# A change to a kernel

A Trainium2 kernel in raw Bass. Each change is traced through the code before it is run; then its result is given, and at the end why.

## The inputs

From the reference program:

~~~python
kernel_name = 'mk_sandwich_d2_jaxref_r8_72d48a'
~~~

The reference program's inputs, by name, type and shape:

~~~text
L0_attn_x: float32 [8, 512, 128]
L0_attn_ln1_w: float32 [6, 128]
L0_attn_ln1_b: float32 [6, 128]
L0_attn_wq: float32 [6, 128, 128]
L0_attn_wk: float32 [6, 128, 128]
L0_attn_wv: float32 [6, 128, 128]
L0_attn_wo: float32 [6, 128, 128]
L0_attn_bo: float32 [6, 128]
L0_attn_ln2_w: float32 [6, 128]
L0_attn_ln2_b: float32 [6, 128]
L0_attn_w1: float32 [6, 128, 512]
L0_attn_w2: float32 [6, 512, 128]
L0_ffn_W_fc: float32 [512, 128]
L0_ffn_W_proj: float32 [128, 512]
L1_attn_Win: float32 [128, 128]
L1_attn_bin_: float32 [128]
L1_attn_A_log: float32 [128, 64]
L1_attn_B: float32 [128, 64]
L1_attn_C: float32 [128, 64]
L1_attn_Dp: float32 [128]
L1_attn_dt: float32 [128]
L1_attn_Wout: float32 [128, 128]
L1_attn_bout: float32 [128]
L1_ffn_W_r: float32 [128, 128]
L1_ffn_W_k: float32 [128, 128]
L1_ffn_W_v: float32 [128, 128]
L1_ffn_mu_r: float32 [128]
L1_ffn_mu_k: float32 [128]
~~~

## The kernel

This version passes the check below. Parts that the changes do not touch are left out, as marked.

~~~python
import numpy as np
import concourse.bass as bass
from concourse import mybir
from contextlib import ExitStack
FP32 = mybir.dt.float32
F32R = mybir.dt.float32r
BF16 = mybir.dt.bfloat16
ALU = mybir.AluOpType
ACT = mybir.ActivationFunctionType
AX = mybir.AxisListType
P = 128
BATCH = 8
SEQ = 512
TILES = SEQ // P
LAYERS = 6
HEADS = 8
DH = P // HEADS
FB = 4
STATES = 64
BINS = 2 * SEQ // P
GROUP = 4
PAIRS = P // 2
EPS = 1e-5
LEAK = 0.01
BETA = 0.9
STEPS = 5
ITEMS = LAYERS * BATCH
def some(value):
    return not isinstance(value, int) or value > 0
def alone(eng, passed, value):
    if not isinstance(value, int):
        eng.sem_inc(passed, 1)
SHARED = [
# ... lines 34 to 64 left out
def seq(t, b):
    return t[:, bass.ds(b * SEQ, SEQ)]
def tile(t, b, j):
    return t[:, bass.ds(b * SEQ + j * P, P)]
# ... lines 69 to 96 left out
    last = (LAYERS - 1) % 2
# ... lines 98 to 100 left out
def live(n):
    if not isinstance(n, int):
        return True, True, True
    return n < ITEMS, 1 <= n <= ITEMS, 2 <= n <= ITEMS + 1
# ... lines 105 to 128 left out
def build(nc, x, qkv, wo, w1, w2, lnc, bo, fcT, proj, winT, woutT, alog, bmat, cmat, dtr, dp, bins_,
          bouts, wrT, wkT, wvT, mu, ident, cent, hmask, iota, fwd, fwdx, inv, out):
    ctx = ExitStack()
    with ctx:
        def sb(name, shape, dt=FP32):
            return ctx.enter_context(nc.sbuf_tensor(name, [P, *shape] if len(shape) == 1 else shape, dt))
        def sem(name):
            return ctx.enter_context(nc.semaphore(name))
        X = sb("X", [BATCH * SEQ])
        XI = sb("XI", [BATCH * SEQ])
        ID = sb("ID", [P])
        CENT = sb("CENT", [P])
        HMASK = sb("HMASK", [P])
        IOTA = sb("IOTA", [P])
        EIGHTH = sb("EIGHTH", [1, P])
        MHALF = sb("MHALF", [2 * TILES])
        IDB = sb("IDB", [P], BF16)
        QKV = [sb(f"QKV{s}", [3 * P]) for s in range(2)]
        WO = [sb(f"WO{s}", [P]) for s in range(2)]
        W1 = [sb(f"W1{s}", [FB * P]) for s in range(2)]
        W2 = [sb(f"W2{s}", [FB * P]) for s in range(2)]
        LNC = [sb(f"LNC{s}", [4]) for s in range(2)]
        BO = [sb(f"BO{s}", [1, P]) for s in range(2)]
        QKH = [sb(f"QKH{s}", [2 * P], F32R) for s in range(2)]
        QKL = [sb(f"QKL{s}", [2 * P], F32R) for s in range(2)]
        WV = [sb(f"WV{s}", [P]) for s in range(2)]
        W1H = [sb(f"W1H{s}", [FB * P], F32R) for s in range(2)]
        W1L = [sb(f"W1L{s}", [FB * P], F32R) for s in range(2)]
        BIAS = [sb(f"BIAS{s}", [2 + FB]) for s in range(2)]
        BM = [sb(f"BM{s}", [P]) for s in range(2)]
        LNP = [sb(f"LNP{i}", [P]) for i in range(2)]
        MBV = sb("MBV", [P])
        STATS, JOIN, RSTD = sb("STATS", [P, 2 * TILES, 6]), sb("JOIN", [P, 6, 2 * TILES]), sb("RSTD", [2 * TILES])
        ST1, MV1, VE1, R1 = sb("ST1", [24]), sb("MV1", [8]), sb("VE1", [4]), sb("R1", [4])
        ST2, MV2, VE2, R2 = sb("ST2", [24]), sb("MV2", [8]), sb("VE2", [4]), sb("R2", [4])
        XR = sb("XR", [SEQ])
        XTF = sb("XTF", [SEQ])
        XTH, XTL = sb("XTH", [SEQ], F32R), sb("XTL", [SEQ], F32R)
        QF, QB = sb("QF", [SEQ]), sb("QB", [SEQ])
        QMX, QSM, QRC = sb("QMX", [32]), sb("QSM", [32]), sb("QRC", [32])
        QS = sb("QS", [SEQ])
        NKM, KSM, KRC = sb("NKM", [1]), sb("KSM", [1]), sb("KRC", [1])
        EK, EKT = sb("EK", [SEQ]), sb("EKT", [SEQ])
        GT, CT, MM = sb("GT", [P]), sb("CT", [P]), sb("MM", [P])
        NM1, ST3, MV3, VE3, R3, NM3 = sb("NM1", [4]), sb("ST3", [24]), sb("MV3", [8]), sb("VE3", [4]), sb("R3", [4]), sb("NM3", [4])
        ST4, MV4, VE4, R4, NM2 = sb("ST4", [24]), sb("MV4", [8]), sb("VE4", [4]), sb("R4", [4]), sb("NM2", [4])
        STX, MVX = sb("STX", [BATCH * TILES * 6]), sb("MVX", [BATCH * TILES * 2])
        VEX, RX = sb("VEX", [BATCH * TILES]), sb("RX", [BATCH * TILES])
        XR2 = sb("XR2", [SEQ])
        X2H, X2L = sb("X2H", [SEQ], F32R), sb("X2L", [SEQ], F32R)
        HA = [sb(f"HA{i}", [SEQ]) for i in range(2)]
        HL = [sb(f"HL{i}", [SEQ]) for i in range(2)]
        FCT = sb("FCT", [FB * P])
        FCH, FCL = sb("FCH", [FB * P], F32R), sb("FCL", [FB * P], F32R)
        PROJ = sb("PROJ", [FB * P])
        SPK = [sb(f"SPK{i}", [SEQ], BF16) for i in range(STEPS)]
        YM, ACC, MEM = sb("YM", [SEQ]), sb("ACC", [SEQ]), sb("MEM", [SEQ])
        SH = sb("SH", [1 + SEQ])
        FWD = sb("FWD", [TILES * BINS * P])
        FWDX = sb("FWDX", [TILES * 2 * P])
        INV = sb("INV", [BINS * SEQ])
        BIG = sb("BIG", [PAIRS * P])
        E2 = BIG
        UALL = BIG[:, 0:BATCH * SEQ]
        YF = BIG[:, BATCH * SEQ:BATCH * SEQ + BINS * SEQ]
        ALOG, BMAT, CMAT, DTR = (sb(n, [PAIRS]) for n in ("ALOG", "BMAT", "CMAT", "DTR"))
        LA, CDB = sb("LA", [PAIRS]), sb("CDB", [PAIRS])
        E1 = sb("E1", [PAIRS * TILES])
        CE1 = sb("CE1", [PAIRS * 2 * TILES])
        DP = sb("DP", [1, P])
        KTM = sb("KTM", [TILES * P])
        KRE, KIM, KRE2 = sb("KRE", [TILES * P]), sb("KIM", [TILES * P]), sb("KRE2", [P])
        WINT, WOUTT, BIN, BOUT = (sb(n, [P]) for n in ("WINT", "WOUTT", "BIN", "BOUT"))
        WINC = sb("WINC", [P])
        WRT, WKT, WVT, MU = sb("WRT", [P]), sb("WKT", [P]), sb("WVT", [P]), sb("MU", [2])
        PS = [ctx.enter_context(nc.psum_tensor(f"PS{i}", [P, SEQ], FP32)) for i in range(8)]
        pXT, pQ, pK, pX2, pH, pY, pW = PS[0], PS[1], PS[2], PS[3], PS[4:6], PS[6], PS[7]
# ... lines 206 to 220 left out
        at = starts
# ... lines 222 to 267 left out
        W_LOADS = 6 * 16
        SSM_LOADS = 6 * 16
        LATE_LOADS = 13 * 16
        @block.tensor
        def _(pe):
            def mm(o, l, r, start=True, stop=True):
                return nc.tensor.matmul(o, l, r, start=start, stop=stop, skip_group_check=True)
            def split3(o, lh, ll, rh, rl):
                mm(o, ll, rh, True, False)
                mm(o, lh, rl, False, False)
                return mm(o, lh, rh, False, True)
            def transposes(o, i):
                for j in range(TILES):
                    last = nc.tensor.transpose(o[:, j * P:(j + 1) * P], i[:, j * P:(j + 1) * P], ID[:, :])
                return last
            def prepare(l, slot, times, part):
                if part == 0:
                    pe.wait_ge(s["w_in"][slot], times * W_LOADS)
                    pe.wait_ge(s["lnp"], l + 1)
                    if some(l):
                        pe.wait_ge(s["bm_out"], l)
                    mm(pW[:, 0:3 * P], LNP[0][:, :], QKV[slot][:, :]).then_inc(s["wqkv_ps"], 1)
                if part == 1:
                    pe.wait_ge(s["wqkv_out"], 2 * (l + 1))
                    mm(pW[:, :], LNP[1][:, :], W1[slot][:, :]).then_inc(s["w1_ps"], 1)
                if part == 2:
                    pe.wait_ge(s["w1_out"], l + 1)
                    mm(pW[:, 0:1], QKV[slot][:, 0:P], LNC[slot][:, 1:2])
                    mm(pW[:, 1:2], QKV[slot][:, 2 * P:3 * P], LNC[slot][:, 1:2])
                    for f in range(FB):
                        last = mm(pW[:, 2 + f:3 + f], W1[slot][:, f * P:(f + 1) * P], LNC[slot][:, 3:4])
                    last.then_inc(s["bias_ps"], 1)
                if part == 3:
                    pe.wait_ge(s["mbv"], l + 1)
                    mm(pW[:, 0:P], MBV[:, :], WO[slot][:, :], True, False)
                    mm(pW[:, 0:P], EIGHTH[0:1, :], BO[slot][0:1, :], False, True).then_inc(s["bm_ps"], 1)
            pe.wait_ge(s["c_in"], 3 * 16)
            pe.wait_ge(s["eighth"], 1)
            for part in range(4):
                prepare(0, 0, 1, part)
            def step(n, b, slots, following):
# ... lines 309 to 384 left out
            pe.wait_ge(s["bm_out"], LAYERS)
            mm(pW[:, :], CENT[:, :], FCT[:, :]).then_inc(s["fc_ps"], 1)
            pe.wait_ge(s["fc_out"], 1)
            mm(pW[:, 0:P], CENT[:, :], WINT[:, :]).then_inc(s["win_ps"], 1)
            pe.wait_ge(s["win_out"], 1)
            pe.wait_ge(s["ce1"], 1)
            pe.wait_ge(s["e2"], PAIRS // 4)
            for i in range(PAIRS):
                last = mm(pW[:, i * 8:i * 8 + 8], E2[:, i * P:(i + 1) * P], CE1[:, i * 8:i * 8 + 8])
            last.then_inc(s["k_ps"], 1)
            def spectrum(unit):
                part, k = divmod(unit, TILES)
                if unit == 0:
                    pe.wait_ge(s["ktm"], 1)
                elif k == 0:
                    pe.wait_ge(s["kf"], part)
                for j in range(TILES):
                    lhs = FWD[:, j * BINS * P + (part % 2) * SEQ + k * P:][:, 0:P]
                    if part == 1 and k == 0:
                        lhs = FWDX[:, j * 2 * P:j * 2 * P + P]
                    if part == 2:
                        lhs = FWDX[:, j * 2 * P + P:(j + 1) * 2 * P]
                    last = mm(pW[:, k * P:(k + 1) * P], lhs, KTM[:, j * P:(j + 1) * P], j == 0, j == TILES - 1)
                if k == TILES - 1 or part == 2:
                    last.then_inc(s["kf_ps"], 1)
            def spiking(n, live):
                if live(6):
                    i = n - 6
                    pe.wait_ge(s["c_xr"], at["c_xr"] + i + 1)
                    if some(i):
                        pe.wait_ge(s["c_xT"], at["c_xT"] + i)
                    transposes(pXT, QS).then_inc(s["c_xT_ps"], 1)
                if live(2):
                    i = n - 2
                    pe.wait_ge(s["s_xr"], i + 1)
                    if some(i):
                        pe.wait_ge(s["s_lo"], i)
                    transposes(pX2, XR2).then_inc(s["s_xT_ps"], 1)
                    pe.wait_ge(s["s_lo"], i + 1)
                    for f in range(FB):
                        o = slice(f * P, (f + 1) * P)
                        k = i * FB + f
                        if some(k - 1):
                            pe.wait_ge(s["s_relu"], at["s_relu"] + k - 1)
                        split3(pH[f % 2][:, :], FCH[:, o], FCL[:, o], X2H[:, :], X2L[:, :]).then_inc(s["s_h_ps"], 1)
                        if f >= 1:
                            proj_block(i, f - 1)
                    proj_block(i, FB - 1)
                if isinstance(n, int) and 2 <= n <= 5:
                    spectrum(n - 2)
                if isinstance(n, int) and 8 <= n <= 12:
                    spectrum(n - 4)
                if live(6):
                    i = n - 6
                    pe.wait_ge(s["c_xT"], at["c_xT"] + i + 1)
                    if some(i):
                        pe.wait_ge(s["c_u"], i)
                    for j in range(TILES):
                        last = mm(pK[:, j * P:(j + 1) * P], XTF[:, j * P:(j + 1) * P], WINC[:, :])
                    last.then_inc(s["c_u_ps"], 1)
                if live(3):
                    i = n - 3
                    if some(i):
                        pe.wait_ge(s["s_zc"], i)
                    for t in range(STEPS):
                        pe.wait_ge(s["s_spk"], i * STEPS + t + 1)
                        last = mm(pQ[:, :], IDB[:, :], SPK[t][:, :], t == 0, t == STEPS - 1)
                    last.then_inc(s["s_cnt"], 1)
            def proj_block(i, f):
                pe.wait_ge(s["s_sq"], at["s_sq"] + i * FB + f + 1)
                if f == 0:
                    if some(i):
                        pe.wait_ge(s["s_y1"], i)
                for j in range(TILES):
                    last = mm(pY[:, j * P:(j + 1) * P], HL[f % 2][:, j * P:(j + 1) * P],
                              PROJ[:, f * P:(f + 1) * P], f == 0 and j == 0, f == FB - 1)
                last.then_inc(s["s_y_ps"], 1)
# ... lines 462 to 525 left out
        def _(pool):
# ... lines 527 to 530 left out
            def rstd(mv, ve, r, eps, summed, count):
                pool.tensor_scalar(ve[:, :], mv[:, :].rearrange("p (j t) -> p j t", t=2)[:, :, 1], eps, 1.0,
                                   ALU.add, ALU.mult).then_inc(summed, 1)
                pool.wait_ge(summed, count)
                return pool.tensor_tensor(r[:, :], ve[:, :], MHALF[:, 0:TILES], ALU.pow)
# ... lines 536 to 577 left out
            def step(n, b, slots, following):
                has_n, has_p, _ = live(n)
                if has_n:
                    pool.wait_ge(s["xTf"], n + 1)
                    pool.tensor_tensor(XTL[:, :], XTF[:, :], XTH[:, :].bitcast(FP32), ALU.subtract).then_inc(s["xTl"], 1)
                has_next = not isinstance(n, int) or n < ITEMS - 1
                if has_p or has_next:
                    join(0 if has_next else TILES, 2 * TILES if has_p else TILES, n + 1)
                if has_n:
                    pool.wait_ge(s["qmax"], n + 1)
                    pool.tensor_tensor(heads(QB[:, :]), heads(QB[:, :]), QMX[:, :].unsqueeze(2).broadcast_to([P, 32, DH]),
                                       ALU.subtract).then_inc(s["q_sub"], 1)
                if has_next:
                    ln1_power(n + 1)
                if has_n:
                    pool.wait_ge(s["q_rec"], n + 1)
                    pool.tensor_tensor(heads(QB[:, :]), heads(QB[:, :]), QRC[:, :].unsqueeze(2).broadcast_to([P, 32, DH]),
                                       ALU.mult).then_inc(s["q_nrm"], 1)
            layers(pool, step)
            def add_to_x(b, z):
                return pool.tensor_tensor(seq(X, b), seq(X, b), z, ALU.add)
            def spiking(n, live):
                if live(5):
                    i = n - 5
                    pool.wait_ge(s["s_zc"], i + 1)
                    add_to_x(i, EK[:, :]).then_inc(s["s_x2"], 1)
                if live(0):
                    pool.wait_ge(s["s_iv"], at["s_iv"] + n + 1)
                    if some(n):
                        pool.wait_ge(s["s_zi"], n)
                        alone(pool, s["pool_passed"], n)
                    rstd(MV1, VE1, R1, EPS, s["si_ve"], at["si_ve"] + n + 1).then_inc(s["si_r"], 1)
                    mean_rstd(MV1, R1, NM1, s["si_r"], n + 1, s["si_mr"], n + 1).then_inc(s["s_ir"], 1)
                if live(1):
                    i = n - 1
                    pool.wait_ge(s["s_zi"], i + 1)
                    add_to_x(i, XR[:, :]).then_inc(s["s_x1"], 1)
                if live(4):
                    i = n - 4
                    pool.wait_ge(s["s_cv"], i + 1)
                    if some(i):
                        pool.wait_ge(s["s_zc"], i)
                        alone(pool, s["pool_passed"], i)
                    rstd(MV3, VE3, R3, EPS * STEPS * STEPS, s["sc_ve"], i + 1).then_inc(s["sc_r"], 1)
                    mean_rstd(MV3, R3, NM3, s["sc_r"], i + 1, s["sc_mr"], i + 1).then_inc(s["s_cr"], 1)
                if live(5):
                    i = n - 5
                    pool.wait_ge(s["c_xv"], at["c_xv"] + i + 1)
                    if some(i):
                        pool.wait_ge(s["c_xr"], at["c_xr"] + i)
                        alone(pool, s["pool_passed"], i)
                    rstd(MV4, VE4, R4, EPS, s["cx_ve"], at["cx_ve"] + i + 1).then_inc(s["c_rs"], 1)
                if live(1):
                    i = n - 1
                    pool.wait_ge(s["s_xv"], at["s_xv"] + i + 1)
                    if some(i):
                        pool.wait_ge(s["s_xr"], i)
                        alone(pool, s["pool_passed"], i)
                    rstd(MV2, VE2, R2, EPS, s["sx_ve"], at["sx_ve"] + i + 1).then_inc(s["s_xrs"], 1)
            pipeline(pool, 6, spiking)
            def project(item):
                pool.wait_ge(s["c_ov"], at["c_ov"] + item + 1)
                if some(item):
                    pool.wait_ge(s["c_zo"], item)
                rstd(MV3, VE3, R3, EPS, s["co_ve"], at["co_ve"] + item + 1).then_inc(s["co_r"], 1)
                mean_rstd(MV3, R3, NM3, s["co_r"], at["co_r"] + item + 1, s["co_mr"], at["co_mr"] + item + 1).then_inc(s["c_or"], 1)
                pool.wait_ge(s["c_zo"], item + 1)
                add_to_x(item, EK[:, :]).then_inc(s["c_x"], 1)
# ... lines 646 to 663 left out
        def _(act):
            def copy(o, i):
                return nc.scalar.activation(o, i, ACT.Copy)
            def normalise(o, i, r, nm):
                for j in range(TILES):
                    cols = slice(j * P, (j + 1) * P)
                    last = nc.scalar.activation(o[:, cols], i[:, cols] if not callable(i) else i(j), ACT.Identity,
                                                bias=nm[:, j:j + 1], scale=r[:, j:j + 1])
                return last
            def prepare(l, slot, times, part):
                if part == 0:
                    act.wait_ge(s["wqkv_ps"], l + 1)
                    copy(QKH[slot][:, :], pW[:, 0:2 * P]).then_inc(s["wqk_hi"], 1)
                    copy(WV[slot][:, :], pW[:, 2 * P:3 * P]).then_inc(s["wqkv_out"], 1)
                if part == 1:
                    act.wait_ge(s["w1_ps"], l + 1)
                    copy(W1H[slot][:, :], pW[:, :]).then_inc(s["w1_hi"], 1)
                if part == 2:
                    act.wait_ge(s["bias_ps"], l + 1)
                    copy(BIAS[slot][:, :], pW[:, 0:2 + FB]).then_inc(s["bias_out"], 1)
                if part == 3:
                    act.wait_ge(s["bm_ps"], l + 1)
                    copy(BM[slot][:, :], pW[:, 0:P]).then_inc(s["bm_out"], 1)
# ... lines 687 to 690 left out
            for p4 in range(PAIRS // 4):
                act.wait_ge(s["e2_arg"], p4 + 1)
                nc.scalar.activation(E2[:, p4 * 512:(p4 + 1) * 512], E2[:, p4 * 512:(p4 + 1) * 512], ACT.Exp).then_inc(s["e2"], 1)
            for part in range(4):
                prepare(0, 0, 1, part)
            def scaled(o, b, first, src=XI, r=RSTD):
                for j in range(TILES):
                    last = nc.scalar.activation(o[:, j * P:(j + 1) * P], tile(src, b, j), ACT.Copy,
                                                scale=r[:, first + j:first + j + 1])
                return last
            def step(n, b, slots, following):
                has_n, has_p, has_m = live(n)
                has_next = not isinstance(n, int) or n < ITEMS - 1
                wa, wp, wf = slots
                m = n - 2
                k0 = m * FB
                def ha(f):
                    if not has_m:
                        return
                    act.wait_ge(s["h_ps"], k0 + f + 1)
                    if some(k0 + f - 1):
                        act.wait_ge(s["hl"], k0 + f - 1)
                    nc.scalar.activation(HA[f % 2][:, :], pH[f % 2][:, :], ACT.Identity,
                                         bias=BIAS[wf][:, 2 + f:3 + f]).then_inc(s["ha"], 1)
                def part(i):
                    if following is not None:
                        prepare(*following, i)
                ha(0)
                ha(1)
                if has_n:
                    act.wait_ge(s["xT_ps"], n + 1)
                    copy(XTH[:, :], pXT[:, :])
                    copy(XTF[:, :], pXT[:, :]).then_inc(s["xTf"], 1)
                part(0)
                ha(2)
                part(1)
                if has_n:
                    act.wait_ge(s["q_ps"], n + 1)
                    nc.scalar.activation(QF[:, :], pQ[:, :], ACT.Identity, bias=BIAS[wa][:, 0:1]).then_inc(s["q_fm"], 1)
                    act.wait_ge(s["kmax"], n + 1)
                    nc.scalar.activation(EK[:, :], pK[:, :], ACT.Exp, bias=NKM[:, 0:1], accum_out=KSM[:, 0:1]).then_inc(s["ek"], 1)
                ha(3)
                if has_n:
                    act.wait_ge(s["ekT_ps"], n + 1)
                    copy(EKT[:, :], pXT[:, :]).then_inc(s["ek_tm"], 1)
                part(2)
                if has_p:
                    act.wait_ge(s["ln2_rstd"], n)
                    scaled(XR2, before(b, 1), TILES).then_inc(s["xr2"], 1)
                if has_n:
                    act.wait_ge(s["g_ps"], n + 1)
                    copy(GT[:, :], pK[:, 0:P]).then_inc(s["gt"], 1)
                if has_p:
                    act.wait_ge(s["x2T_ps"], n)
                    copy(X2H[:, :], pX2[:, :]).then_inc(s["x2h"], 1)
                if has_n:
                    act.wait_ge(s["q_sub"], n + 1)
                    nc.scalar.activation(QB[:, :], QB[:, :], ACT.Exp).then_inc(s["q_exp"], 1)
                if has_next:
                    act.wait_ge(s["ln1_rstd"], n + 2)
                    scaled(XR, before(b, -1), 0).then_inc(s["xr"], 1)
                part(3)
# ... lines 753 to 755 left out
            act.wait_ge(s["fc_ps"], 1)
            copy(FCH[:, :], pW[:, :]).then_inc(s["fc_hi"], 1)
            act.wait_ge(s["win_ps"], 1)
            copy(WINC[:, :], pW[:, 0:P]).then_inc(s["win_out"], 1)
            def spiking(n, live):
                if live(3):
                    i = n - 3
                    act.wait_ge(s["s_y_ps"], at["s_y_ps"] + (i + 1) * FB)
                    if some(i):
                        act.wait_ge(s["s_acc"], i * (STEPS - 1))
                    copy(YM[:, :], pY[:, :]).then_inc(s["s_y1"], 1)
                if live(2):
                    i = n - 2
                    act.wait_ge(s["s_xrs"], at["s_xrs"] + i + 1)
                    if some(i):
                        act.wait_ge(s["s_xT_ps"], at["s_xT_ps"] + i)
                    scaled(XR2, i, 0, X, R2).then_inc(s["s_xr"], 1)
                if live(6):
                    i = n - 6
                    act.wait_ge(s["c_rs"], at["c_rs"] + i + 1)
                    if some(i):
                        act.wait_ge(s["c_xT_ps"], at["c_xT_ps"] + i)
                    scaled(QS, i, 0, X, R4).then_inc(s["c_xr"], 1)
                if live(2):
                    act.wait_ge(s["s_xT_ps"], at["s_xT_ps"] + n - 2 + 1)
                    copy(X2H[:, :], pX2[:, :]).then_inc(s["s_hi"], 1)
                if live(0):
                    act.wait_ge(s["s_ir"], at["s_ir"] + n + 1)
                    if some(n):
                        act.wait_ge(s["s_x1"], n)
                    normalise(XR[:, :], lambda j: tile(XI, n, j), R1, NM1).then_inc(s["s_zi"], 1)
                if isinstance(n, int) and n == 1:
                    act.wait_ge(s["k_ps"], 1)
                    for h in range(2):
                        last = copy(KTM[:, :].rearrange("p (q h i) -> p h i q", q=TILES, h=2)[:, h],
                                    pW[:, :].rearrange("p (i h q) -> p h i q", h=2, q=TILES)[:, h])
                    last.then_inc(s["k_out"], 1)
                if live(6):
                    i = n - 6
                    act.wait_ge(s["c_xT_ps"], at["c_xT_ps"] + i + 1)
                    if some(i):
                        act.wait_ge(s["c_u_ps"], at["c_u_ps"] + i)
                    copy(XTF[:, :], pXT[:, :]).then_inc(s["c_xT"], 1)
                if live(2):
                    i = n - 2
                    for f in range(FB):
                        k = i * FB + f
                        act.wait_ge(s["s_h_ps"], at["s_h_ps"] + k + 1)
                        nc.scalar.activation(HA[f % 2][:, :], pH[f % 2][:, :], ACT.Relu).then_inc(s["s_relu"], 1)
                        act.wait_ge(s["s_relu"], at["s_relu"] + k + 1)
                        if some(k - 1):
                            act.wait_ge(s["s_y_ps"], at["s_y_ps"] + k - 1)
                        nc.scalar.activation(HL[f % 2][:, :], HA[f % 2][:, :], ACT.Square).then_inc(s["s_sq"], 1)
                if live(4):
                    i = n - 4
                    act.wait_ge(s["s_cr"], i + 1)
                    if some(i):
                        act.wait_ge(s["s_x2"], i)
                    normalise(EK[:, :], pQ[:, :], R3, NM3).then_inc(s["s_zc"], 1)
                for part, (when, o, width) in enumerate(((5, KRE, SEQ), (11, KIM, SEQ), (12, KRE2, P))):
                    if isinstance(n, int) and n == when:
                        act.wait_ge(s["kf_ps"], part + 1)
                        copy(o[:, :], pW[:, 0:width]).then_inc(s["kf"], 1)
            pipeline(act, 6, spiking)
            def inverse(g, i):
# ... lines 821 to 862 left out
        def _(dve):
            tt, ts, stt = nc.vector.tensor_tensor, nc.vector.tensor_scalar, nc.vector.scalar_tensor_tensor
            def stats(src, st, mv, parted, count):
                for j in range(TILES):
                    last = nc.vector.bn_stats(st[:, j * 6:(j + 1) * 6], src(j))
                last.then_inc(parted, 1)
                dve.wait_ge(parted, count)
                alone(dve, s["dve_passed"], count)
                for j in range(TILES):
                    last = nc.vector.bn_aggr(mv[:, 2 * j:2 * j + 2], st[:, j * 6:(j + 1) * 6])
                return last
            nc.vector.memset(EIGHTH[0:1, :], 1.0 / HEADS).then_inc(s["eighth"], 1)
            def prepare(l, slot, times, part):
                if part == 0:
                    dve.wait_ge(s["w_in"][slot], times * W_LOADS)
                    ts(LNP[0][:, :], CENT[:, :], LNC[slot][:, 0:1], None, ALU.mult)
                    ts(LNP[1][:, :], CENT[:, :], LNC[slot][:, 2:3], None, ALU.mult).then_inc(s["lnp"], 1)
                if part == 1:
                    dve.wait_ge(s["wqk_hi"], l + 1)
                    dve.wait_ge(s["wqkv_out"], 2 * l + 1)
                    tt(QKL[slot][:, :], pW[:, 0:2 * P], QKH[slot][:, :].bitcast(FP32), ALU.subtract).then_inc(s["wqkv_out"], 1)
                if part == 2:
                    dve.wait_ge(s["w1_hi"], l + 1)
                    tt(W1L[slot][:, :], pW[:, :], W1H[slot][:, :].bitcast(FP32), ALU.subtract).then_inc(s["w1_out"], 1)
                if part == 3:
                    dve.wait_ge(s["bias_out"], l + 1)
                    ts(MBV[:, :], HMASK[:, :], BIAS[slot][:, 1:2], None, ALU.mult).then_inc(s["mbv"], 1)
                if part == 4:
                    dve.wait_ge(s["bm_out"], l + 1)
                    dve.sem_inc(s["w_ready"], 1)
# ... lines 893 to 917 left out
            nc.vector.tensor_copy(IDB[:, :], ID[:, :])
            nc.vector.memset(SH[:, 0:1], 0.0).then_inc(s["sh0"], 1)
            prepare(0, 0, 1, 0)
            dve.wait_ge(s["x_in"], 16 * BATCH)
            with dve.Fori(0, BATCH) as b:
                for j in range(TILES):
                    last = nc.vector.bn_stats(STX[:, bass.ds(b * (TILES * 6) + j * 6, 6)], tile(X, b, j))
                last.then_inc(s["i_st"], 1)
            dve.wait_ge(s["i_st"], BATCH)
            for b in range(BATCH):
                for j in range(b * TILES, (b + 1) * TILES):
                    last = nc.vector.bn_aggr(MVX[:, 2 * j:2 * j + 2], STX[:, 6 * j:6 * j + 6])
                last.then_inc(s["i_var"], 1)
            for part in range(1, 5):
                prepare(0, 0, 1, part)
            dve.wait_ge(s["i_var"], BATCH)
            for b in range(BATCH):
# ... lines 935 to 945 left out
            def step(n, b, slots, following):
# ... lines 947 to 1022 left out
            dve.wait_ge(s["fc_hi"], 1)
            tt(FCL[:, :], pW[:, :], FCH[:, :].bitcast(FP32), ALU.subtract).then_inc(s["fc_out"], 1)
            def spiking(n, live):
                if isinstance(n, int) and n == 2:
                    dve.wait_ge(s["k_out"], 1)
                    tt(KTM[0:1, 0:P], KTM[0:1, 0:P], DP[0:1, :], ALU.add).then_inc(s["ktm"], 1)
                if live(4):
                    i = n - 4
                    dve.wait_ge(s["s_cnt"], at["s_cnt"] + i + 1)
                    if some(i):
                        dve.wait_ge(s["s_cr"], i)
                        alone(dve, s["dve_passed"], i)
                    stats(lambda j: pQ[:, j * P:(j + 1) * P], ST3, MV3, s["scv_st"], i + 1).then_inc(s["s_cv"], 1)
                if live(0):
                    if some(n):
                        dve.wait_ge(s["s_ir"], at["s_ir"] + n)
                        alone(dve, s["dve_passed"], n)
                    stats(lambda j: tile(XI, n, j), ST1, MV1, s["siv_st"], at["siv_st"] + n + 1).then_inc(s["s_iv"], 1)
                if live(5):
                    i = n - 5
                    dve.wait_ge(s["s_x2"], i + 1)
                    if some(i):
                        dve.wait_ge(s["c_rs"], at["c_rs"] + i)
                    alone(dve, s["dve_passed"], i + 1)
                    stats(lambda j: tile(X, i, j), ST4, MV4, s["cxv_st"], at["cxv_st"] + i + 1).then_inc(s["c_xv"], 1)
                if live(2):
                    i = n - 2
                    dve.wait_ge(s["s_hi"], at["s_hi"] + i + 1)
                    tt(X2L[:, :], pX2[:, :], X2H[:, :].bitcast(FP32), ALU.subtract).then_inc(s["s_lo"], 1)
                if live(1):
                    i = n - 1
                    dve.wait_ge(s["s_x1"], i + 1)
                    if some(i):
                        dve.wait_ge(s["s_xrs"], at["s_xrs"] + i)
                    alone(dve, s["dve_passed"], i + 1)
                    stats(lambda j: tile(X, i, j), ST2, MV2, s["sxv_st"], at["sxv_st"] + i + 1).then_inc(s["s_xv"], 1)
                if live(3):
                    i = n - 3
                    dve.wait_ge(s["s_y1"], i + 1)
                    if some(i):
                        dve.wait_ge(s["s_cnt"], at["s_cnt"] + i)
                    mem = YM
                    for t in range(STEPS):
                        ts(SPK[t][:, :], mem[:, :], 1.0, None, ALU.is_gt).then_inc(s["s_spk"], 1)
                        if t == STEPS - 1:
                            break
                        stt(out=ACC[:, :], in0=mem[:, :], scalar=BETA, in1=YM[:, :], op0=ALU.mult,
                            op1=ALU.add).then_inc(s["s_acc"], 1)
                        dve.wait_ge(s["s_spk"], i * STEPS + t + 1)
                        dve.wait_ge(s["s_acc"], i * (STEPS - 1) + t + 1)
                        mem = MEM
                        tt(MEM[:, :], ACC[:, :], SPK[t][:, :], ALU.subtract).then_inc(s["s_mem"], 1)
                        dve.wait_ge(s["s_mem"], i * (STEPS - 1) + t + 1)
                if live(6):
                    i = n - 6
                    dve.wait_ge(s["c_u_ps"], at["c_u_ps"] + i + 1)
                    tt(tiles(UALL[:, bass.ds(i * SEQ, SEQ)]), tiles(pK[:, :]), BIN[:, :].unsqueeze(1).broadcast_to([P, TILES, P]),
                       ALU.add).then_inc(s["c_u"], 1)
            pipeline(dve, 6, spiking)
            def forward(g, k):
# ... lines 1083 to 1133 left out
_ARGS = ["x", "qkv", "wo", "w1", "w2", "lnc", "bo", "fcT", "proj", "winT", "woutT", "alog", "bmat", "cmat", "dtr", "dp",
# ... lines 1135 to 1151 left out
def kernel(**inputs):
# ... lines 1153 to 1190 left out
    for name in _ARGS:
        v = np.ascontiguousarray(lay[name])
        arrays[f"in_{name}"] = v
        args.append(nc.dram_tensor(f"in_{name}", v.shape, mybir.dt.from_np(v.dtype), kind="ExternalInput").ap())
    args.append(nc.dram_tensor("out_0", (BATCH, SEQ, P), FP32, kind="ExternalOutput").ap())
# ... lines 1196 to 1199 left out
~~~

## The check

Each version is built for the chip and then run in the instruction-level simulator with its race detector on. The run must end, and the outputs must be finite and agree with the reference within bounds. A version can fail by a data race, a semaphore race, a deadlock, NaN or inf, wrong values, a read of memory that it has not written, or a refusal by the build. The simulator fills memory that was never written with NaN and refuses most reads of bytes that still belong to an earlier tile.

## Change 1, to the kernel above

~~~diff
--- before.py
+++ after.py
@@ -305,6 +305,13 @@
             pe.wait_ge(s["eighth"], 1)
             for part in range(4):
                 prepare(0, 0, 1, part)
+                if part == 0:
+                    pe.wait_ge(s["ce1"], 1)
+                pe.wait_ge(s["e2"], (part + 1) * PAIRS // 16)
+                for i in range(part * PAIRS // 4, (part + 1) * PAIRS // 4):
+                    last = mm(pH[0][:, i * 8:i * 8 + 8], E2[:, i * P:(i + 1) * P], CE1[:, i * 8:i * 8 + 8])
+            last.then_inc(s["k_ps"], 1)
+            pe.wait_ge(s["k_out"], 1)
             def step(n, b, slots, following):
                 has_n, has_p, has_m = live(n)
                 wa, wp, wf = slots
@@ -387,11 +394,6 @@
             pe.wait_ge(s["fc_out"], 1)
             mm(pW[:, 0:P], CENT[:, :], WINT[:, :]).then_inc(s["win_ps"], 1)
             pe.wait_ge(s["win_out"], 1)
-            pe.wait_ge(s["ce1"], 1)
-            pe.wait_ge(s["e2"], PAIRS // 4)
-            for i in range(PAIRS):
-                last = mm(pW[:, i * 8:i * 8 + 8], E2[:, i * P:(i + 1) * P], CE1[:, i * 8:i * 8 + 8])
-            last.then_inc(s["k_ps"], 1)
             def spectrum(unit):
                 part, k = divmod(unit, TILES)
                 if unit == 0:
@@ -408,34 +410,42 @@
                 if k == TILES - 1 or part == 2:
                     last.then_inc(s["kf_ps"], 1)
             def spiking(n, live):
+                m = n - 2
+                def hidden(f):
+                    if not live(2):
+                        return
+                    if f == 0:
+                        pe.wait_ge(s["s_lo"], m + 1)
+                    k = m * FB + f
+                    if some(k - 1):
+                        pe.wait_ge(s["s_relu"], at["s_relu"] + k - 1)
+                    o = slice(f * P, (f + 1) * P)
+                    split3(pH[f % 2][:, :], FCH[:, o], FCL[:, o], X2H[:, :], X2L[:, :]).then_inc(s["s_h_ps"], 1)
+                def projected(f):
+                    if live(2):
+                        proj_block(m, f)
+                hidden(0)
+                hidden(1)
+                projected(0)
+                hidden(2)
+                projected(1)
+                hidden(3)
                 if live(6):
                     i = n - 6
                     pe.wait_ge(s["c_xr"], at["c_xr"] + i + 1)
                     if some(i):
                         pe.wait_ge(s["c_xT"], at["c_xT"] + i)
                     transposes(pXT, QS).then_inc(s["c_xT_ps"], 1)
-                if live(2):
-                    i = n - 2
-                    pe.wait_ge(s["s_xr"], i + 1)
-                    if some(i):
-                        pe.wait_ge(s["s_lo"], i)
+                projected(2)
+                if live(1):
+                    pe.wait_ge(s["s_xr"], n)
                     transposes(pX2, XR2).then_inc(s["s_xT_ps"], 1)
-                    pe.wait_ge(s["s_lo"], i + 1)
-                    for f in range(FB):
-                        o = slice(f * P, (f + 1) * P)
-                        k = i * FB + f
-                        if some(k - 1):
-                            pe.wait_ge(s["s_relu"], at["s_relu"] + k - 1)
-                        split3(pH[f % 2][:, :], FCH[:, o], FCL[:, o], X2H[:, :], X2L[:, :]).then_inc(s["s_h_ps"], 1)
-                        if f >= 1:
-                            proj_block(i, f - 1)
-                    proj_block(i, FB - 1)
-                if isinstance(n, int) and 2 <= n <= 5:
+                if isinstance(n, int) and n <= 5:
+                    spectrum(n)
+                if isinstance(n, int) and 8 <= n <= 10:
                     spectrum(n - 2)
-                if isinstance(n, int) and 8 <= n <= 12:
-                    spectrum(n - 4)
+                projected(3)
                 if live(6):
-                    i = n - 6
                     pe.wait_ge(s["c_xT"], at["c_xT"] + i + 1)
                     if some(i):
                         pe.wait_ge(s["c_u"], i)
@@ -693,6 +703,11 @@
                 nc.scalar.activation(E2[:, p4 * 512:(p4 + 1) * 512], E2[:, p4 * 512:(p4 + 1) * 512], ACT.Exp).then_inc(s["e2"], 1)
             for part in range(4):
                 prepare(0, 0, 1, part)
+            act.wait_ge(s["k_ps"], 1)
+            for h in range(2):
+                last = copy(KTM[:, :].rearrange("p (q h i) -> p h i q", q=TILES, h=2)[:, h],
+                            pH[0][:, :].rearrange("p (i h q) -> p h i q", h=2, q=TILES)[:, h])
+            last.then_inc(s["k_out"], 1)
             def scaled(o, b, first, src=XI, r=RSTD):
                 for j in range(TILES):
                     last = nc.scalar.activation(o[:, j * P:(j + 1) * P], tile(src, b, j), ACT.Copy,
@@ -758,61 +773,59 @@
             act.wait_ge(s["win_ps"], 1)
             copy(WINC[:, :], pW[:, 0:P]).then_inc(s["win_out"], 1)
             def spiking(n, live):
-                if live(3):
-                    i = n - 3
-                    act.wait_ge(s["s_y_ps"], at["s_y_ps"] + (i + 1) * FB)
-                    if some(i):
-                        act.wait_ge(s["s_acc"], i * (STEPS - 1))
-                    copy(YM[:, :], pY[:, :]).then_inc(s["s_y1"], 1)
-                if live(2):
-                    i = n - 2
-                    act.wait_ge(s["s_xrs"], at["s_xrs"] + i + 1)
-                    if some(i):
-                        act.wait_ge(s["s_xT_ps"], at["s_xT_ps"] + i)
-                    scaled(XR2, i, 0, X, R2).then_inc(s["s_xr"], 1)
+                m = n - 2
+                def squared(f):
+                    if not live(2):
+                        return
+                    k = m * FB + f
+                    act.wait_ge(s["s_h_ps"], at["s_h_ps"] + k + 1)
+                    nc.scalar.activation(HA[f % 2][:, :], pH[f % 2][:, :], ACT.Relu).then_inc(s["s_relu"], 1)
+                    act.wait_ge(s["s_relu"], at["s_relu"] + k + 1)
+                    if some(k - 1):
+                        act.wait_ge(s["s_y_ps"], at["s_y_ps"] + k - 1)
+                    nc.scalar.activation(HL[f % 2][:, :], HA[f % 2][:, :], ACT.Square).then_inc(s["s_sq"], 1)
+                squared(0)
+                squared(1)
                 if live(6):
                     i = n - 6
                     act.wait_ge(s["c_rs"], at["c_rs"] + i + 1)
                     if some(i):
                         act.wait_ge(s["c_xT_ps"], at["c_xT_ps"] + i)
                     scaled(QS, i, 0, X, R4).then_inc(s["c_xr"], 1)
-                if live(2):
-                    act.wait_ge(s["s_xT_ps"], at["s_xT_ps"] + n - 2 + 1)
+                squared(2)
+                if live(1):
+                    i = n - 1
+                    act.wait_ge(s["s_xrs"], at["s_xrs"] + i + 1)
+                    if some(i):
+                        act.wait_ge(s["s_xT_ps"], at["s_xT_ps"] + i)
+                    scaled(XR2, i, 0, X, R2).then_inc(s["s_xr"], 1)
+                squared(3)
+                if live(1):
+                    act.wait_ge(s["s_xT_ps"], at["s_xT_ps"] + n)
                     copy(X2H[:, :], pX2[:, :]).then_inc(s["s_hi"], 1)
+                if live(6):
+                    i = n - 6
+                    act.wait_ge(s["c_xT_ps"], at["c_xT_ps"] + i + 1)
+                    if some(i):
+                        act.wait_ge(s["c_u_ps"], at["c_u_ps"] + i)
+                    copy(XTF[:, :], pXT[:, :]).then_inc(s["c_xT"], 1)
                 if live(0):
                     act.wait_ge(s["s_ir"], at["s_ir"] + n + 1)
                     if some(n):
                         act.wait_ge(s["s_x1"], n)
                     normalise(XR[:, :], lambda j: tile(XI, n, j), R1, NM1).then_inc(s["s_zi"], 1)
-                if isinstance(n, int) and n == 1:
-                    act.wait_ge(s["k_ps"], 1)
-                    for h in range(2):
-                        last = copy(KTM[:, :].rearrange("p (q h i) -> p h i q", q=TILES, h=2)[:, h],
-                                    pW[:, :].rearrange("p (i h q) -> p h i q", h=2, q=TILES)[:, h])
-                    last.then_inc(s["k_out"], 1)
-                if live(6):
-                    i = n - 6
-                    act.wait_ge(s["c_xT_ps"], at["c_xT_ps"] + i + 1)
-                    if some(i):
-                        act.wait_ge(s["c_u_ps"], at["c_u_ps"] + i)
-                    copy(XTF[:, :], pXT[:, :]).then_inc(s["c_xT"], 1)
                 if live(2):
-                    i = n - 2
-                    for f in range(FB):
-                        k = i * FB + f
-                        act.wait_ge(s["s_h_ps"], at["s_h_ps"] + k + 1)
-                        nc.scalar.activation(HA[f % 2][:, :], pH[f % 2][:, :], ACT.Relu).then_inc(s["s_relu"], 1)
-                        act.wait_ge(s["s_relu"], at["s_relu"] + k + 1)
-                        if some(k - 1):
-                            act.wait_ge(s["s_y_ps"], at["s_y_ps"] + k - 1)
-                        nc.scalar.activation(HL[f % 2][:, :], HA[f % 2][:, :], ACT.Square).then_inc(s["s_sq"], 1)
+                    act.wait_ge(s["s_y_ps"], at["s_y_ps"] + (m + 1) * FB)
+                    if some(m):
+                        act.wait_ge(s["s_acc"], m * (STEPS - 1))
+                    copy(YM[:, :], pY[:, :]).then_inc(s["s_y1"], 1)
                 if live(4):
                     i = n - 4
                     act.wait_ge(s["s_cr"], i + 1)
                     if some(i):
                         act.wait_ge(s["s_x2"], i)
                     normalise(EK[:, :], pQ[:, :], R3, NM3).then_inc(s["s_zc"], 1)
-                for part, (when, o, width) in enumerate(((5, KRE, SEQ), (11, KIM, SEQ), (12, KRE2, P))):
+                for part, (when, o, width) in enumerate(((3, KRE, SEQ), (9, KIM, SEQ), (10, KRE2, P))):
                     if isinstance(n, int) and n == when:
                         act.wait_ge(s["kf_ps"], part + 1)
                         copy(o[:, :], pW[:, 0:width]).then_inc(s["kf"], 1)
@@ -919,19 +932,20 @@
             nc.vector.memset(SH[:, 0:1], 0.0).then_inc(s["sh0"], 1)
             prepare(0, 0, 1, 0)
             dve.wait_ge(s["x_in"], 16 * BATCH)
-            with dve.Fori(0, BATCH) as b:
-                for j in range(TILES):
-                    last = nc.vector.bn_stats(STX[:, bass.ds(b * (TILES * 6) + j * 6, 6)], tile(X, b, j))
-                last.then_inc(s["i_st"], 1)
-            dve.wait_ge(s["i_st"], BATCH)
+            for b in range(BATCH + 1):
+                if b < BATCH:
+                    for j in range(b * TILES, (b + 1) * TILES):
+                        last = nc.vector.bn_stats(STX[:, 6 * j:6 * j + 6], X[:, j * P:(j + 1) * P])
+                    last.then_inc(s["i_st"], 1)
+                if b:
+                    dve.wait_ge(s["i_st"], b)
+                    for j in range((b - 1) * TILES, b * TILES):
+                        last = nc.vector.bn_aggr(MVX[:, 2 * j:2 * j + 2], STX[:, 6 * j:6 * j + 6])
+                    last.then_inc(s["i_var"], 1)
             for b in range(BATCH):
-                for j in range(b * TILES, (b + 1) * TILES):
-                    last = nc.vector.bn_aggr(MVX[:, 2 * j:2 * j + 2], STX[:, 6 * j:6 * j + 6])
-                last.then_inc(s["i_var"], 1)
-            for part in range(1, 5):
-                prepare(0, 0, 1, part)
-            dve.wait_ge(s["i_var"], BATCH)
-            for b in range(BATCH):
+                if b % 2 == 0:
+                    prepare(0, 0, 1, b // 2 + 1)
+                dve.wait_ge(s["i_var"], b + 1)
                 dve.wait_ge(s["i_rstd"], b + 1)
                 for j in range(b * TILES, (b + 1) * TILES):
                     last = ts(XI[:, j * P:(j + 1) * P], X[:, j * P:(j + 1) * P], MVX[:, 2 * j:2 * j + 1], RX[:, j:j + 1],
@@ -943,6 +957,8 @@
                     last = nc.vector.bn_stats(STATS[:, first + j, :], tile(XI, b, j))
                 return last
             ln_stats(0, 0).then_inc(s["stats_ready"], 1)
+            dve.wait_ge(s["k_out"], 1)
+            tt(KTM[0:1, 0:P], KTM[0:1, 0:P], DP[0:1, :], ALU.add).then_inc(s["ktm"], 1)
             def step(n, b, slots, following):
                 has_n, has_p, has_m = live(n)
                 wa, wp, wf = slots
@@ -1022,33 +1038,16 @@
             dve.wait_ge(s["resid2"], ITEMS)
             dve.wait_ge(s["fc_hi"], 1)
             tt(FCL[:, :], pW[:, :], FCH[:, :].bitcast(FP32), ALU.subtract).then_inc(s["fc_out"], 1)
+            def bn_parts(src, st, half, parted):
+                for j in range(2 * half, 2 * half + 2):
+                    last = nc.vector.bn_stats(st[:, j * 6:(j + 1) * 6], src(j))
+                if half:
+                    last.then_inc(parted, 1)
+            def bn_join(st, mv):
+                for j in range(TILES):
+                    last = nc.vector.bn_aggr(mv[:, 2 * j:2 * j + 2], st[:, j * 6:(j + 1) * 6])
+                return last
             def spiking(n, live):
-                if isinstance(n, int) and n == 2:
-                    dve.wait_ge(s["k_out"], 1)
-                    tt(KTM[0:1, 0:P], KTM[0:1, 0:P], DP[0:1, :], ALU.add).then_inc(s["ktm"], 1)
-                if live(4):
-                    i = n - 4
-                    dve.wait_ge(s["s_cnt"], at["s_cnt"] + i + 1)
-                    if some(i):
-                        dve.wait_ge(s["s_cr"], i)
-                        alone(dve, s["dve_passed"], i)
-                    stats(lambda j: pQ[:, j * P:(j + 1) * P], ST3, MV3, s["scv_st"], i + 1).then_inc(s["s_cv"], 1)
-                if live(0):
-                    if some(n):
-                        dve.wait_ge(s["s_ir"], at["s_ir"] + n)
-                        alone(dve, s["dve_passed"], n)
-                    stats(lambda j: tile(XI, n, j), ST1, MV1, s["siv_st"], at["siv_st"] + n + 1).then_inc(s["s_iv"], 1)
-                if live(5):
-                    i = n - 5
-                    dve.wait_ge(s["s_x2"], i + 1)
-                    if some(i):
-                        dve.wait_ge(s["c_rs"], at["c_rs"] + i)
-                    alone(dve, s["dve_passed"], i + 1)
-                    stats(lambda j: tile(X, i, j), ST4, MV4, s["cxv_st"], at["cxv_st"] + i + 1).then_inc(s["c_xv"], 1)
-                if live(2):
-                    i = n - 2
-                    dve.wait_ge(s["s_hi"], at["s_hi"] + i + 1)
-                    tt(X2L[:, :], pX2[:, :], X2H[:, :].bitcast(FP32), ALU.subtract).then_inc(s["s_lo"], 1)
                 if live(1):
                     i = n - 1
                     dve.wait_ge(s["s_x1"], i + 1)
@@ -1056,23 +1055,64 @@
                         dve.wait_ge(s["s_xrs"], at["s_xrs"] + i)
                     alone(dve, s["dve_passed"], i + 1)
                     stats(lambda j: tile(X, i, j), ST2, MV2, s["sxv_st"], at["sxv_st"] + i + 1).then_inc(s["s_xv"], 1)
+                def parts(t, half):
+                    if t == 0 and live(0):
+                        if half == 0 and some(n):
+                            dve.wait_ge(s["s_ir"], at["s_ir"] + n)
+                            alone(dve, s["dve_passed"], n)
+                        return bn_parts(lambda j: tile(XI, n, j), ST1, half, s["siv_st"])
+                    if t == 1 and live(4):
+                        if half == 0:
+                            dve.wait_ge(s["s_cnt"], at["s_cnt"] + n - 3)
+                            if some(n - 4):
+                                dve.wait_ge(s["s_cr"], n - 4)
+                            alone(dve, s["dve_passed"], n - 3)
+                        return bn_parts(lambda j: pQ[:, j * P:(j + 1) * P], ST3, half, s["scv_st"])
+                    if t == 2 and live(5):
+                        if half == 0:
+                            dve.wait_ge(s["s_x2"], n - 4)
+                            if some(n - 5):
+                                dve.wait_ge(s["c_rs"], at["c_rs"] + n - 5)
+                            alone(dve, s["dve_passed"], n - 4)
+                        return bn_parts(lambda j: tile(X, n - 5, j), ST4, half, s["cxv_st"])
+                def joined(t):
+                    if t == 1 and live(0):
+                        dve.wait_ge(s["siv_st"], at["siv_st"] + n + 1)
+                        alone(dve, s["dve_passed"], n + 1)
+                        bn_join(ST1, MV1).then_inc(s["s_iv"], 1)
+                    if t == 2 and live(4):
+                        dve.wait_ge(s["scv_st"], n - 3)
+                        alone(dve, s["dve_passed"], n - 3)
+                        bn_join(ST3, MV3).then_inc(s["s_cv"], 1)
+                    if t == 3 and live(5):
+                        dve.wait_ge(s["cxv_st"], at["cxv_st"] + n - 4)
+                        alone(dve, s["dve_passed"], n - 4)
+                        bn_join(ST4, MV4).then_inc(s["c_xv"], 1)
+                i = n - 3
                 if live(3):
-                    i = n - 3
                     dve.wait_ge(s["s_y1"], i + 1)
                     if some(i):
                         dve.wait_ge(s["s_cnt"], at["s_cnt"] + i)
-                    mem = YM
-                    for t in range(STEPS):
+                mem = YM
+                for t in range(STEPS):
+                    if live(3):
+                        if t:
+                            dve.wait_ge(s["s_mem"], i * (STEPS - 1) + t)
                         ts(SPK[t][:, :], mem[:, :], 1.0, None, ALU.is_gt).then_inc(s["s_spk"], 1)
-                        if t == STEPS - 1:
-                            break
-                        stt(out=ACC[:, :], in0=mem[:, :], scalar=BETA, in1=YM[:, :], op0=ALU.mult,
-                            op1=ALU.add).then_inc(s["s_acc"], 1)
+                        if t < STEPS - 1:
+                            stt(out=ACC[:, :], in0=mem[:, :], scalar=BETA, in1=YM[:, :], op0=ALU.mult,
+                                op1=ALU.add).then_inc(s["s_acc"], 1)
+                    joined(t)
+                    parts(t, 0)
+                    if live(3) and t < STEPS - 1:
                         dve.wait_ge(s["s_spk"], i * STEPS + t + 1)
                         dve.wait_ge(s["s_acc"], i * (STEPS - 1) + t + 1)
                         mem = MEM
                         tt(MEM[:, :], ACC[:, :], SPK[t][:, :], ALU.subtract).then_inc(s["s_mem"], 1)
-                        dve.wait_ge(s["s_mem"], i * (STEPS - 1) + t + 1)
+                    parts(t, 1)
+                    if t == 3 and live(1):
+                        dve.wait_ge(s["s_hi"], at["s_hi"] + n)
+                        tt(X2L[:, :], pX2[:, :], X2H[:, :].bitcast(FP32), ALU.subtract).then_inc(s["s_lo"], 1)
                 if live(6):
                     i = n - 6
                     dve.wait_ge(s["c_u_ps"], at["c_u_ps"] + i + 1)
~~~

### Trace

1. The hunks, in order.
 - PE prologue: the 64 `E2`/`CE1` matmuls move from `pW` after the layers to `pH[0]` between the `prepare` parts (`e2`, `ce1`, `k_ps`, `k_out`).
 - PE after the layers: that old block goes.
 - PE `spiking`: `hidden`/`projected` interleaved; the `pX2` transposes move from `live(2)` to `live(1)`; spectrum units are renumbered.
 - ACT prologue: the `KTM` copies from `pH[0]`.
 - ACT `spiking`: reordered; `XR2` and `X2H` at `live(1)`, `YM` at `live(2)`, the `kf` copies at n = 3, 9, 10.
 - DVE prologue: `Fori` over `STX` unrolled and pipelined with `bn_aggr`; `prepare` parts interleaved with the `XI` loop; the `KTM`+`DP` add placed after `ln_stats(0, 0)`.
 - DVE `spiking`: the `ST2` stats come first; `ST1`, `ST3`, `ST4` are spread over the spike steps; `X2L` at t == 3.
 - Pool: no hunk touches it.

2. Prologue matmuls. `pe.wait_ge(s["e2"], (part + 1) * PAIRS // 16)` gives 4, 8, 12, 16. Part 0 reads pairs 0..15, columns 0..2047, and four exps of 512 columns cover 2048. Part 3 ends at pair 63, column 8191, after 16 exps. Output columns run 0..511, one bank, PS[4]. Does anything else use PS[4] then? `prepare` uses `pW` only, and `pe.wait_ge(s["k_out"], 1)` precedes the definition of `step`, so layer use of `pH[0]` follows the ACT reads. The Trainium skill's page on TensorE says matmuls complete in program order, so `k_ps` on the last one covers all 64. The bank is safe.

3. Can the prologue block? ACT finishes 16 exps, then runs `prepare` 0..3, then waits for `k_ps`. PE emits `wqkv_ps` before it waits for `ce1` and `e2`, and the exps do not visibly depend on PE. DVE reaches `wait_ge(s["k_out"], 1)` after all its parts 1..4, so PE's `wqkv_out`, `w1_out` and `mbv` waits are served. The makers of `e2_arg` and `ce1` are in lines left out; the printed lines show no cycle.

4. DVE statistics prologue. b = 0: four `bn_stats`, `i_st` 1. b = 1: four more, `i_st` 2, then wait for 1 and aggregate tiles 0..3. b = 8: wait for 8, aggregate 28..31. `STX` indices 6j match the old `b * 24 + j * 6`. The `XI` loop runs `prepare` at b = 0, 2, 4, 6, parts 1..4, all four. That closes.

5. `KTM` and `DP`. The add waits for `k_out`, and PE's `spectrum(0)` waits for `ktm`. `SSM_LOADS` counts six loads, and the left-out loading lines decide which wait covers `DP`. Nothing printed contradicts an early arrival, so this rests there.

6. Spectrum schedule. n = 0..5 gives units 0..5; n = 8, 9, 10 gives 6, 7, 8. Part 0 ends at n = 3, and ACT copies `KRE` at n = 3. Unit 4 at n = 4 waits for `kf` 1. Part 1 ends at n = 9 and is copied at n = 9; unit 8 at n = 10 waits for `kf` 2. The pairs agree.

7. X2 path. Does the copy of item n-1 into `X2H` overwrite item n-2 while PE reads it? PE issues `hidden(0)`..`hidden(3)` for m = n-2 before the transposes of item n-1, and ACT waits for `s_xT_ps` n before copying. TensorE completes in order, so the reads are over. `pX2` is reused after `hidden(0)` waited for `s_lo` m+1, that is, the earlier `X2L` subtraction. At n = 1 there is no earlier spiking item. Ordered.

8. YM path. At n, ACT copies item n-2 after `s_acc` (n-2)·4. DVE's item n-3 issues its fourth `stt` at t == 3 of iteration n, before it waits for `s_hi` n, so this order is served. `pY` is reused after `s_y1` m, given in iteration n-1. Nothing found there.

9. DVE against Pool, a pair where only one side changed. New DVE order in `spiking(n)`: first
 `if live(1): ... dve.wait_ge(s["s_x1"], i + 1)` with i = n-1, so `s_x1` >= n. Only later, in the t loop, `parts(0, 0)`, `parts(0, 1)` make the `ST1` statistics for item n, and `joined(1)` increments `s_iv`.
 Pool order in `spiking(n)`: `live(5)` add, then `live(0)`: `pool.wait_ge(s["s_iv"], at["s_iv"] + n + 1)`, `rstd`, `mean_rstd`; then `live(1)`: `pool.wait_ge(s["s_zi"], i + 1)` and `add_to_x(i, XR[:, :]).then_inc(s["s_x1"], 1)`.
 Does Pool at some n need DVE's `s_iv` of the same n, while DVE needs Pool's `s_x1` of the same n?

10. By hand. n = 0: DVE skips `live(1)`. At t = 0 it runs both halves of `ST1`; at t = 1 `joined(1)` waits for `siv_st` at+1 and gives `s_iv` at+1. Pool passes its `live(0)` wait, and `s_ir` reaches at+1. ACT normalises item 0 into `XR`, and `s_zi` reaches 1.
 n = 1: DVE enters with i = 0 and waits for `s_x1` >= 1. Pool enters n = 1: `live(5)` is false; `live(0)` waits for `s_iv` >= at+2. Pool's add of item 0, the only printed increment of `s_x1`, stands after that wait. DVE's second `s_iv` increment stands after the `s_x1` wait. Each waits for the other.

11. Could another increment free it? In the passing order DVE ran the `live(0)` stats, giving `s_iv` n+1, before `live(1)` asked for `s_x1`, so Pool went through. Here that order is reversed and Pool keeps its own. `at["s_iv"]` only offsets a starting count, and `s_x1` is used without offset, so it starts the phase from 0. `alone` does nothing for an integer n. The left-out `pipeline` decides how n is enumerated, but both engines call it with depth 6, and at any n with both stages live the same two waits face each other. Waits on one engine's stream are taken in order, so Pool cannot reach its add early. The cycle stands.

12. Consequences at n = 1. ACT waits for `s_xrs` 1 before `XR2`, which Pool and DVE never give; PE waits for `s_xr` 1. All stop, so no later iteration is reached.

13. Weighing. Prologue, spectrum, X2 and YM hand-offs close on the printed waits. The DVE/Pool cycle over `s_x1` and `s_iv` arises on every schedule at the second trip of the spiking pipeline. No race, bad value or refusal was found ahead of it. The forecast is a deadlock.

Verdict before the run: it deadlocks (chance of passing: 3 in 100).

### Result

The version deadlocked.

~~~text
DeadlockException: Deadlock detected!
simulate(): machine quiescent with 57 timeline(s) still parked — deadlock:
  core 0 I-181: parked on SemWait { wait: SyncWait { sync_type: semaphore, id: 121, ant_name: Some("d_out"), wait_mode: sem_ge_reg, wait_value: None, wait_reg: Some("SP_tmp_178") }, receive_overhead_ns: 0 }
  core 0 I-1913: parked on SemWait { wait: SyncWait { sync_type: semaphore, id: 178, ant_name: Some("s_xr"), wait_mode: sem_ge_imm, wait_value: Some(1), wait_reg: None }, receive_overhead_ns: 29 }
  core 0 I-3427: parked on SemWait { wait: SyncWait { sync_type: semaphore, id: 208, ant_name: Some("i_var"), wait_mode: sem_ge_imm, wait_valu
~~~

## Trying a fix

Steps 9 and 10 found this cycle. The parked `s_xr` wait for 1 is PE's at n = 1; the cut `i_var` line is likely Pool's `s_iv` wait through a shared semaphore. Pool must supply `s_x1` before waiting for `s_iv`, which keeps DVE's new order.

~~~diff
--- before.py
+++ after.py
@@ -612,4 +612,8 @@
                     pool.wait_ge(s["s_zc"], i + 1)
                     add_to_x(i, EK[:, :]).then_inc(s["s_x2"], 1)
+                if live(1):
+                    i = n - 1
+                    pool.wait_ge(s["s_zi"], i + 1)
+                    add_to_x(i, XR[:, :]).then_inc(s["s_x1"], 1)
                 if live(0):
                     pool.wait_ge(s["s_iv"], at["s_iv"] + n + 1)
@@ -619,8 +623,4 @@
                     rstd(MV1, VE1, R1, EPS, s["si_ve"], at["si_ve"] + n + 1).then_inc(s["si_r"], 1)
                     mean_rstd(MV1, R1, NM1, s["si_r"], n + 1, s["si_mr"], n + 1).then_inc(s["s_ir"], 1)
-                if live(1):
-                    i = n - 1
-                    pool.wait_ge(s["s_zi"], i + 1)
-                    add_to_x(i, XR[:, :]).then_inc(s["s_x1"], 1)
                 if live(4):
                     i = n - 4
~~~

Pool's add at n needs `s_zi` n, which ACT gives in iteration n-1, so `s_x1` n no longer depends on DVE's iteration n. DVE then supplies `s_iv`, `s_cv` and `c_xv` before its `s_hi` wait, in Pool's order, and Pool reaches `s_xrs`. No count changes. ACT still rewrites `XR` only after `s_x1`. The remaining risk is a race in later iterations that the stop at n = 1 hid, or in the left-out `pipeline`. Chance of passing: 86 in 100.

The patched version passed the check.

The passing run confirms that taking Pool's add before its `live(0)` block ends the deadlock and the check found no further fault behind it in the simulator; the patched version was not run on a chip. The patch cures the fault and keeps DVE's new order. It gives up only Pool's issue of the item n power ahead of the item n-1 add. Reading the parked `i_var` as `s_iv` was a guess at the left-out `SHARED`.

## Why change 1 failed

Each engine takes its waits in issue order, so two engines' streams must offer each other's increments in compatible orders; the printed code decides this. Before the change, DVE's `live(0)` statistics stood ahead of its `live(1)` statistics, which matched Pool's order and protected the pair. A chip would hang too: the Trainium skill's page on debugging hangs lists unsatisfiable semaphore waits as a cause.

The trace in hindsight. The forecast was right. Steps 9 to 11 decided it, by setting DVE's new order against Pool's unchanged one and running n = 0 and n = 1.

Step 12 says "ACT waits for `s_xrs` 1"; the code waits for `at["s_xrs"] + i + 1`, so at["s_xrs"] + 1, with the offset not printed. Steps 7 and 8 drop offsets in the same way: the code waits for at["s_xT_ps"] + n and at["s_hi"] + n, which does not change their order arguments.

Step 5 rested on left-out loading lines, step 3 on the unseen makers of `e2_arg` and `ce1`, and step 11 on the left-out `pipeline`. The stop at `s_xr` 1 shows PE beyond the prologue and the layers, which settles step 3's doubt. The trace named no second fault, and the patched version's run showed none.

To carry over. When one engine's stages in a software pipeline are reordered, check each wait it now takes earlier against the partner engine's unchanged order at the first trip where both stages are live: the partner must not need, before its increment, directly or through another engine, something that this engine gives only after that wait.
